# A change to a kernel

A Trainium2 kernel in Tile for eight cores. Each change is traced through the code before it is run; then its result is given, and at the end why.

## The inputs

From the reference program:

~~~python
kernel_name = 'mk_decoder_postln_d1_seqx_r4_14c534'
~~~

The reference program's inputs, by name, type and shape, before any split over the cores:

~~~text
x: bfloat16 [4, 512, 256]
ctx_1024: bfloat16 [4, 512, 256]
L0_attn_Wq: bfloat16 [256, 128]
L0_attn_Wk: bfloat16 [256, 128]
L0_attn_Wg1: bfloat16 [256, 16]
L0_attn_Wg2: bfloat16 [16, 128]
L0_attn_Wv: bfloat16 [256, 256]
L0_attn_Wg: bfloat16 [256, 256]
L0_attn_bg: bfloat16 [256]
L0_attn_Wo: bfloat16 [256, 256]
L0_xattn_W_q: bfloat16 [256, 256]
L0_xattn_W_k: bfloat16 [256, 256]
L0_xattn_W_v: bfloat16 [256, 256]
L0_xattn_W_o: bfloat16 [256, 256]
L0_xattn_b_o: bfloat16 [256]
L0_ffn_W_r: bfloat16 [256, 256]
L0_ffn_W_k: bfloat16 [256, 256]
L0_ffn_W_v: bfloat16 [256, 256]
L0_ffn_mu_r: bfloat16 [256]
L0_ffn_mu_k: bfloat16 [256]
~~~

## The kernel

This version passes the check below.

~~~python
import numpy as np
import concourse.bass as bass
import concourse.tile as tile
from concourse import mybir
from concourse.libnrt import PhysicalAddress, get_dma_mask_from_physical, logical_to_physical_core_id
BF = mybir.dt.bfloat16
F32 = mybir.dt.float32
ACTF = mybir.ActivationFunctionType
ALU = mybir.AluOpType
AX = mybir.AxisListType
GROUPS = [list(range(8))]
def input_shard_spec():
    b = (("core_a", "core_b"), None, None)
    return {"x": b, "ctx_1024": b}
def _consts():
    p = np.arange(128)
    ident = np.eye(128)
    ones = np.ones((128, 128))
    ones128 = np.full((128, 128), 1.0 / 128.0)
    later = (p[:, None] > p[None, :]).astype(np.float64)
    ind = (p[:, None] // 8 == np.arange(16)[None, :]).astype(np.float64)
    bd = (p[:, None] // 8 == np.arange(256)[None, :] // 16).astype(np.float64)
    return np.concatenate([ident, ones, ones128, later, ind, bd], axis=1)
def _np_bf16(a):
    import ml_dtypes
    return np.ascontiguousarray(a).astype(ml_dtypes.bfloat16)
def kernel(tc: tile.TileContext, ins: dict, outs: list) -> None:
    nc = tc.nc
    out = outs[0]
    cst_d = nc.inline_tensor(_np_bf16(_consts()), name="cst_tab")
    qm = (np.arange(128)[:, None] // 16 == np.arange(8)[None, :]).astype(np.float64)
    qmask_d = nc.inline_tensor(_np_bf16(np.repeat(qm[:, :, None], 128, axis=2)), name="qmask_tab")
    core = np.zeros((8, 128, 1))
    core[1::2] = 1.0
    core_d = nc.inline_tensor(core.astype(np.float32), name="core_tab")
    from contextlib import ExitStack
    V, A, G = nc.vector, nc.scalar, nc.gpsimd
    mm = nc.tensor.matmul
    with ExitStack() as es:
        sb = es.enter_context(tc.sbuf_pool(name="sb", bufs=1))
        ps2 = es.enter_context(tc.psum_pool(name="ps2", bufs=2))
        ps = es.enter_context(tc.psum_pool(name="ps", bufs=3))
        psa = es.enter_context(tc.psum_pool(name="psa", bufs=1))
        def S(shape, dt, name):
            return sb.tile(shape, dt, name=name)
        def P2(shape, name, dt=F32):
            return ps2.tile(shape, dt, name=name, tag="big")
        def P1(shape, name, dt=F32):
            return ps.tile(shape, dt, name=name, tag="one")
        def PA(shape, name, dt=F32):
            return psa.tile(shape, dt, name=name, tag="av")
        es.enter_context(tc.manual_schedule())
        todo = []
        def at(t, fn, *a):
            todo.append((t, len(todo), fn, a))
        epsc = S([128, 1], F32, "epsc")
        eps8 = S([128, 1], F32, "eps8")
        c40 = S([128, 1], F32, "c40")
        zero = S([128, 128], BF, "zero")
        wg1 = S([128, 2, 128], BF, "wg1")
        wg2 = S([128, 128], BF, "wg2")
        recv = S([128, 2], BF, "recv")
        every = [S([128, 8, 256], BF, f"every{T}") for T in range(2)]
        V.memset(wg1[:], 0.0)
        V.memset(wg2[:], 0.0)
        V.memset(epsc[:], 1e-5)
        V.memset(eps8[:], 8e-5)
        V.memset(c40[:], 40.0)
        V.memset(zero[:], 0.0)
        V.memset(recv[:], 0.0)
        x_d, c_d = ins["x"], ins["ctx_1024"]
        cst = S([128, 784], BF, "cst")
        xo = S([128, 2, 256], BF, "xo")
        xp = S([128, 2, 256], BF, "xp")
        ctx = S([128, 4, 256], BF, "ctx")
        flag = S([128, 1], F32, "flag")
        def wload(eng, name, cols, key):
            t = S([128, 2, cols], BF, name)
            eng.dma_start(out=t[:], in_=ins[key][:, :].rearrange("(n p) c -> p n c", p=128))
            return t
        def bload(eng, name, key):
            t = S([128, 256], BF, name)
            eng.dma_start(out=t[:], in_=ins[key][None, :].to_broadcast((128, 256)))
            return t
        wv = wload(nc.scalar, "wv", 256, "L0_attn_Wv")
        nc.scalar.dma_start(out=cst[:, 0:128], in_=cst_d[:, 0:128])
        nc.scalar.dma_start(out=wg1[:, :, 0:16], in_=ins["L0_attn_Wg1"][:, :].rearrange("(n p) c -> p n c", p=128))
        nc.scalar.dma_start(out=wg2[0:16, :], in_=ins["L0_attn_Wg2"][:, :])
        nc.scalar.preload_act_table_set("natural_log_exp_and_others")
        pid = nc.sync.partition_id()
        half = pid % 2
        nc.sync.dma_start(out=xo[:], in_=x_d[0, bass.ds(half * 256, 256), :].rearrange("(n p) c -> p n c", p=128))
        nc.sync.dma_start(out=xp[:], in_=x_d[0, 0:256, :].rearrange("(n p) c -> p n c", p=128))
        wk = wload(nc.sync, "wk", 128, "L0_attn_Wk")
        wq = wload(nc.sync, "wq", 128, "L0_attn_Wq")
        nc.sync.dma_start(out=flag[:], in_=core_d[bass.ds(pid, 1), :, :].rearrange("a p c -> p (a c)"))
        wg = wload(nc.sync, "wg", 256, "L0_attn_Wg")
        bg = bload(nc.sync, "bg", "L0_attn_bg")
        nc.sync.dma_start(out=ctx[:], in_=c_d[0].rearrange("(n p) c -> p n c", p=128))
        xwk = wload(nc.sync, "xwk", 256, "L0_xattn_W_k")
        xwv = wload(nc.sync, "xwv", 256, "L0_xattn_W_v")
        wo = wload(nc.sync, "wo", 256, "L0_attn_Wo")
        xwq = wload(nc.sync, "xwq", 256, "L0_xattn_W_q")
        bo = bload(nc.sync, "bo", "L0_xattn_b_o")
        xwo = wload(nc.sync, "xwo", 256, "L0_xattn_W_o")
        fwr = wload(nc.sync, "fwr", 256, "L0_ffn_W_r")
        fwk = wload(nc.sync, "fwk", 256, "L0_ffn_W_k")
        fwv = wload(nc.sync, "fwv", 256, "L0_ffn_W_v")
        mu = S([128, 2, 2], BF, "mu")
        qmask = S([128, 8, 128], BF, "qmask")
        nc.gpsimd.dma_start(out=cst[:, 128:784], in_=cst_d[:, 128:784])
        with nc.allow_non_contiguous_dma(reason="256 two-byte values each"):
            nc.gpsimd.dma_start(out=mu[:, 0, :], in_=ins["L0_ffn_mu_r"].rearrange("(n p) -> p n", p=128))
            nc.gpsimd.dma_start(out=mu[:, 1, :], in_=ins["L0_ffn_mu_k"].rearrange("(n p) -> p n", p=128))
        nc.gpsimd.dma_start(out=qmask[:], in_=qmask_d[:, :, :])
        ident = cst[:, 0:128]
        ones = cst[:, 128:256]
        ones128 = cst[:, 256:384]
        later = cst[:, 384:512]
        ind = cst[:, 512:528]
        bdm = cst[:, 528:784]
        va = S([128, 4, 16, 17], BF, "va")
        G.memset(va[:, :, :, 16:17], 1.0)
        def transpose(dst, src):
            nc.tensor.transpose(dst, src, ident)
        psum = {}
        def tsl(T):
            return slice(T * 128, (T + 1) * 128)
        def transposes(src, j, name):
            pt = psum[name] = P1([128, 2, 256], name, BF)
            for i in range(2):
                for c in range(2):
                    transpose(pt[:, c, i * 128 : (i + 1) * 128], src[:, j + i, c * 128 : (c + 1) * 128])
        wvc = S([128, 2, 256], BF, "wvc")
        wvm = S([128, 32], F32, "wvm")
        wvr = S([128, 2, 16, 16, 8], BF, "wvr")
        def head_means():
            V.tensor_reduce(wvm[:], wv[:].rearrange("p c (h v) -> p (c h) v", v=16), AX.X, ALU.add)
            V.tensor_scalar(wvm[:], wvm[:], 1.0 / 16.0, None, ALU.mult)
        def centre(c):
            V.tensor_tensor(
                wvc[:, c, :].rearrange("p (h v) -> p h v", v=16),
                wv[:, c, :].rearrange("p (h v) -> p h v", v=16),
                wvm[:, 16 * c : 16 * c + 16].unsqueeze(2).to_broadcast((128, 16, 16)),
                ALU.subtract,
            )
        def replicate(eng, c, b):
            eng.tensor_copy(
                out=wvr[:, c, 8 * b : 8 * b + 8],
                in_=wvc[:, c, :].rearrange("p (h v) -> p v h", v=16)[:, 8 * b : 8 * b + 8, :].unsqueeze(3).to_broadcast((128, 8, 16, 8)),
            )
        wg1T = S([128, 256], BF, "wg1T")
        wgg = S([128, 2, 128], BF, "wgg")
        def g1t():
            p = psum["g1"] = P1([128, 256], "g1p", BF)
            for c in range(2):
                transpose(p[:, c * 128 : (c + 1) * 128], wg1[:, c, :])
        def g12():
            p = psum["g12"] = P1([128, 2, 128], "ggp")
            for c in range(2):
                mm(p[:, c, :], lhsT=wg1T[:, c * 128 : (c + 1) * 128], rhs=wg2[:], start=True, stop=True)
        xoT = S([128, 2, 256], BF, "xoT")
        xpT = S([128, 2, 256], BF, "xpT")
        qkT = S([128, 2, 256], BF, "qkT")
        ga = S([128, 2, 128], F32, "ga")
        lown = S([128, 2, 128], F32, "lown")
        g = S([128, 2, 128], F32, "g")
        gz = S([128, 8, 128], F32, "gz")
        def lanes(name, w_, T):
            p = psum[name, T] = P1([128, 128], name)
            for c in range(2):
                mm(p[:], lhsT=w_[:, c, :], rhs=xoT[:, c, tsl(T)], start=c == 0, stop=c == 1)
        def lcopy(name, i, T):
            A.copy(out=qkT[:, i, tsl(T)], in_=psum[name, T][:])
        def gates_a(T):
            A.activation(ga[:, T, :], psum["kg", T][:], ACTF.Abs)
            A.activation(ga[:, T, :], ga[:, T, :], ACTF.Exp, scale=-1.0)
        def gates_b(T):
            A.activation(ga[:, T, :], ga[:, T, :], ACTF.Ln, bias=1.0)
        def gates_c(T):
            V.scalar_tensor_tensor(lown[:, T, :], psum["kg", T][:], 0.0, ga[:, T, :], ALU.min, ALU.subtract)
        def gates_d(T):
            A.activation(g[:, T, :], lown[:, T, :], ACTF.Exp, scale=1.0 / 16.0)
        def gates_rep():
            G.memset(gz[:, :, 0:1], 0.0)
            G.tensor_copy(out=gz[:, :, 1:128], in_=g[:, 1, 1:128].unsqueeze(1).to_broadcast((128, 8, 127)))
        vrs = S([128, 2, 2, 8, 128], BF, "vrs")
        u = S([128, 2, 2, 8, 128], BF, "u")
        st = S([128, 2, 2, 8, 128], BF, "st")
        w = S([128, 2, 2, 8, 128], BF, "w")
        def values(name, T, b, j0=0, n=8):
            vr = psum[name] = P2([128, n, 128], name)
            for j in range(n):
                for c in range(2):
                    mm(vr[:, j, :], lhsT=wvr[:, c, 8 * b + j0 + j].rearrange("p h k -> p (h k)"), rhs=xoT[:, c, tsl(T)], start=c == 0, stop=c == 1)
        def vcopy(name, T, b):
            A.copy(out=vrs[:, T, b], in_=psum[name][:])
        def umul(eng, T, b, j0=0, n=8, name=None):
            src = psum[name][:] if name else vrs[:, T, b, j0 : j0 + n]
            eng.tensor_tensor(u[:, T, b, j0 : j0 + n], src, qkT[:, 0, tsl(T)].unsqueeze(1).to_broadcast((128, n, 128)), ALU.mult)
        def wmul(eng, T, b, j0=0, n=8):
            eng.tensor_tensor(w[:, T, b, j0 : j0 + n], st[:, T, b, j0 : j0 + n], qkT[:, 1, tsl(T)].unsqueeze(1).to_broadcast((128, n, 128)), ALU.mult)
        def scan(T, b, j, n=1):
            V.tensor_tensor_scan(
                st[:, T, b, j : j + n, :].rearrange("p j f -> p (j f)"),
                g[:, T, :] if n == 1 else gz[:, 0:n, :].rearrange("p j f -> p (j f)"),
                u[:, T, b, j : j + n, :].rearrange("p j f -> p (j f)"),
                0.0,
                ALU.mult,
                ALU.add,
            )
        def scans(T, b, j0, j1):
            for j in range(j0, j1):
                scan(T, b, j)
        at(2.6, head_means)
        at(3.5, centre, 0)
        at(3.5, g1t)
        at(3.9, lambda: V.tensor_copy(out=wg1T[:], in_=psum["g1"][:]))
        at(4.0, replicate, G, 0, 0)
        at(4.1, centre, 1)
        at(4.3, g12)
        at(4.45, replicate, V, 1, 0)
        at(4.5, transposes, xo, 0, "xoTp")
        at(5.0, lambda: V.tensor_copy(out=wgg[:], in_=psum["g12"][:]))
        at(5.0, replicate, G, 0, 1)
        at(5.1, transposes, xp, 0, "xpTp")
        at(5.15, lambda: A.copy(out=xoT[:, :, 128:256], in_=psum["xoTp"][:, :, 128:256]))
        at(5.4, lambda: V.tensor_copy(out=xoT[:, :, 0:128], in_=psum["xoTp"][:, :, 0:128]))
        at(5.45, lambda: V.tensor_copy(out=xpT[:], in_=psum["xpTp"][:]))
        at(5.6, lanes, "kg", wgg, 1)
        at(5.7, lanes, "k", wk, 1)
        at(5.8, replicate, V, 1, 1)
        at(5.85, values, "vr10a", 1, 0, 0, 4)
        at(5.9, gates_a, 1)
        at(6.4, lcopy, "k", 0, 1)
        at(6.5, gates_b, 1)
        at(6.9, gates_c, 1)
        at(7.0, umul, V, 1, 0, 0, 4, "vr10a")
        at(7.1, gates_d, 1)
        at(7.3, values, "vr10b", 1, 0, 4, 4)
        at(7.5, gates_rep)
        at(7.8, scans, 1, 0, 0, 4)
        at(8.9, umul, V, 1, 0, 4, 4, "vr10b")
        at(9.7, scans, 1, 0, 4, 8)
        at(8.2, values, "vr11", 1, 1)
        at(9.1, vcopy, "vr11", 1, 1)
        at(10.0, lanes, "q", wq, 1)
        at(10.6, lcopy, "q", 1, 1)
        at(10.4, umul, G, 1, 1, 4, 4)
        at(11.1, umul, V, 1, 1, 0, 4)
        at(11.6, wmul, G, 1, 0)
        at(12.0, scan, 1, 1, 0, 4)
        at(14.0, scan, 1, 1, 4, 4)
        at(15.5, wmul, V, 1, 1)
        tm = [(1, 0), (1, 1), (0, 0)]
        gt = S([128, 3, 128], F32, "gt")
        ltok = S([128, 3, 128], BF, "ltok")
        vt = S([128, 3, 256], BF, "vt")
        er = S([128, 3, 128], F32, "er")
        kt = S([128, 3, 128], BF, "kt")
        dec = S([128, 2, 128], F32, "dec")
        qd = S([128, 3, 128], BF, "qd")
        bds = S([128, 2, 256], BF, "bds")
        def tokens(name, w_, pool):
            p = psum[name] = pool([128, 3, 128], name)
            for i, (a, n) in enumerate(tm):
                for c in range(2):
                    mm(p[:, i, :], lhsT=(xoT, xpT)[a][:, c, tsl(n)], rhs=w_[:, c, :], start=c == 0, stop=c == 1)
        def tvalues(i):
            a, n = tm[i]
            p = psum["vp%d" % i] = P1([128, 256], "vp")
            for c in range(2):
                mm(p[:], lhsT=(xoT, xpT)[a][:, c, tsl(n)], rhs=wvc[:, c, :], start=c == 0, stop=c == 1)
        def tvcopy(i):
            p = psum["vp%d" % i]
            if tm[i][0]:
                A.activation(vt[:, i, :], p[:], ACTF.Copy, scale=flag[:])
            else:
                A.copy(out=vt[:, i, :], in_=p[:])
        def tgates_a():
            A.activation(gt[:], psum["kt"][:], ACTF.Abs)
            A.activation(gt[:], gt[:], ACTF.Exp, scale=-1.0)
            A.activation(gt[:], gt[:], ACTF.Ln, bias=1.0)
        def tgates_b():
            V.scalar_tensor_tensor(ltok[:], psum["kt"][:], 0.0, gt[:], ALU.min, ALU.subtract)
        def suffix():
            rp = psum["rp"] = P1([128, 3, 128], "rp")
            mm(rp[:, 0, :], lhsT=later, rhs=ltok[:, 0, :], start=True, stop=False)
            mm(rp[:, 0, :], lhsT=ones, rhs=ltok[:, 1, :], start=False, stop=True)
            mm(rp[:, 1, :], lhsT=later, rhs=ltok[:, 1, :], start=True, stop=True)
            mm(rp[:, 2, :], lhsT=later, rhs=ltok[:, 2, :], start=True, stop=True)
        def states():
            stp = psum["st"] = P1([128, 2, 256], "stp")
            mm(stp[:, 0, :], lhsT=kt[:, 0, :], rhs=vt[:, 0, :], start=True, stop=False)
            mm(stp[:, 0, :], lhsT=kt[:, 1, :], rhs=vt[:, 1, :], start=False, stop=True)
            mm(stp[:, 1, :], lhsT=kt[:, 2, :], rhs=vt[:, 2, :], start=True, stop=True)
        def decay(T):
            V.tensor_tensor_scan(dec[:, T, :], g[:, T, :], zero[:], 1.0, ALU.mult, ALU.add)
        def qdecay():
            G.tensor_tensor(qd[:, 0:2, :], dec[:], qkT[:, 1, :].rearrange("p (t f) -> p t f", t=2), ALU.mult)
            G.tensor_scalar(qd[:, 2, :], qd[:, 1, :], dec[:, 0, 127:128], None, ALU.mult)
        at(6.9, tokens, "kt", wgg, P1)
        at(7.6, tgates_a)
        at(8.85, tgates_b)
        at(9.2, suffix)
        at(9.6, tokens, "kp", wk, PA)
        at(10.2, lambda: A.activation(er[:], psum["rp"][:], ACTF.Exp, scale=1.0 / 16.0))
        for i in range(3):
            at(10.3 + i * 0.3, tvalues, i)
            at(10.8 + i * 0.4, tvcopy, i)
        at(11.3, lambda: V.tensor_tensor(kt[:], psum["kp"][:], er[:], ALU.mult))
        at(12.2, states)
        at(13.2, lambda: V.tensor_tensor(bds[:], psum["st"][:], bdm.unsqueeze(1).to_broadcast((128, 2, 256)), ALU.mult))
        at(11.3, lanes, "kg", wgg, 0)
        at(11.4, lanes, "k", wk, 0)
        at(11.5, lanes, "q", wq, 0)
        at(11.9, gates_a, 0)
        at(12.3, gates_b, 0)
        at(12.35, lcopy, "k", 0, 0)
        at(12.36, lcopy, "q", 1, 0)
        at(12.7, gates_c, 0)
        at(12.8, gates_d, 0)
        at(13.2, decay, 1)
        at(13.4, decay, 0)
        at(13.7, qdecay)
        at(12.3, values, "vr00", 0, 0)
        at(14.3, vcopy, "vr00", 0, 0)
        at(13.5, values, "vr01", 0, 1)
        at(15.2, vcopy, "vr01", 0, 1)
        at(15.2, umul, G, 0, 0, 0, 4)
        at(16.3, umul, G, 0, 0, 4, 4)
        at(17.4, umul, G, 0, 1)
        ez = S([128, 2, 256], F32, "ez")
        zc = S([128, 2, 256], F32, "zc")
        gate = S([128, 2, 256], F32, "gate")
        def gate_mm(T):
            zp = psum["z"] = P1([128, 256], "zp")
            for c in range(2):
                mm(zp[:], lhsT=xoT[:, c, tsl(T)], rhs=wg[:, c, :], start=c == 0, stop=False)
            mm(zp[:], lhsT=ones128, rhs=bg[:], start=False, stop=True)
        def gate_a(T):
            A.activation(zc[:, T, :], psum["z"][:], ACTF.Relu, bias=c40[:])
            A.activation(ez[:, T, :], zc[:, T, :], ACTF.Exp, scale=-1.0, bias=c40[:])
        def gate_b(T):
            A.activation(ez[:, T, :], ez[:, T, :], ACTF.Ln, bias=1.0)
            A.activation(ez[:, T, :], ez[:, T, :], ACTF.Exp, scale=-1.0)
        def gate_out(T):
            V.scalar_tensor_tensor(gate[:, T, :], zc[:, T, :], 40.0, ez[:, T, :], ALU.subtract, ALU.mult)
        at(12.2, gate_mm, 1)
        at(12.9, gate_a, 1)
        at(13.7, gate_b, 1)
        at(15.45, gate_out, 1)
        at(18.9, gate_mm, 0)
        at(21.0, gate_a, 0)
        at(23.0, gate_b, 0)
        at(24.5, gate_out, 0)
        x2 = S([128, 2, 256], BF, "x2")
        x2T = S([128, 2, 260], BF, "x2T")
        x1s = S([128, 2, 256], BF, "x1s")
        qbds = S([128, 2, 2, 8, 128], BF, "qbds")
        mvs, rss = {}, {}
        def ln_stats(yp, name):
            st6 = S([128, 6], F32, name + "6")
            mvs[name] = S([128, 2], F32, name + "mv")
            V.bn_stats(out=st6[:], in_=yp)
            V.bn_aggr(out=mvs[name][:], in_=st6[:])
        def ln_rs(name):
            rs = rss[name] = S([128, 1], F32, name + "rs")
            A.activation(rs[:], mvs[name][:, 1:2], ACTF.Ln, bias=epsc[:])
            A.activation(rs[:], rs[:], ACTF.Exp, scale=-0.5)
        def ln_out(yp, name, dst):
            V.tensor_scalar(dst, yp, mvs[name][:, 0:1], rss[name][:], ALU.subtract, ALU.mult)
        def transpose_tile(src, name):
            pt = psum[name] = P1([128, 2, 128], name, BF)
            for c in range(2):
                transpose(pt[:, c, :], src[:, c * 128 : (c + 1) * 128])
        sqs = S([128, 2, 256], F32, "sqs")
        ss = S([128, 2, 16], F32, "ss")
        ogs = S([128, 2, 256], F32, "ogs")
        ogn = S([128, 2, 256], BF, "ogn")
        ogT = S([128, 2, 2, 128], BF, "ogT")
        x1T = S([128, 2, 2, 128], BF, "x1T")
        qs = S([128, 2, 2, 128], BF, "qs")
        def o_mm(T):
            op = psum["o%d" % T] = P1([128, 256], "op")
            opv = op[:].rearrange("p (h v) -> p h v", v=16)
            mm(op[:], lhsT=qd[:, T, :], rhs=bds[:, T, :], start=True, stop=False, skip_group_check=True)
            if T == 1:
                mm(op[:], lhsT=qd[:, 2, :], rhs=bds[:, 0, :], start=False, stop=False, skip_group_check=True)
            for b in range(2):
                for j in range(8):
                    mm(opv[:, :, 8 * b + j], lhsT=w[:, T, b, j, :], rhs=ind, start=False, stop=True, skip_group_check=True)
        def o_sq(T):
            op = psum["o%d" % T]
            A.activation(sqs[:, T, :], op[:], ACTF.Square)
        def o_sum(T):
            V.tensor_reduce(ss[:, T, :], sqs[:, T, :].rearrange("p (h v) -> p h v", v=16), AX.X, ALU.add)
            V.tensor_tensor(ogs[:, T, :], psum["o%d" % T][:], gate[:, T, :], ALU.mult)
        def o_rs(T):
            A.activation(ss[:, T, :], ss[:, T, :], ACTF.Ln, scale=1.0 / 16.0, bias=eps8[:])
            A.activation(ss[:, T, :], ss[:, T, :], ACTF.Exp, scale=-0.5)
        def o_norm(T):
            V.tensor_tensor(
                ogn[:, T, :].rearrange("p (h v) -> p h v", v=16),
                ogs[:, T, :].rearrange("p (h v) -> p h v", v=16),
                ss[:, T, :].unsqueeze(2).to_broadcast((128, 16, 16)),
                ALU.mult,
            )
        def y1_mm(T):
            yp = psum["y1%d" % T] = P1([128, 256], "y1")
            mm(yp[:], lhsT=ident, rhs=xo[:, T, :], start=True, stop=False)
            for c in range(2):
                mm(yp[:], lhsT=ogT[:, T, c, :], rhs=wo[:, c, :], start=False, stop=c == 1)
        def q_mm(T):
            qp = psum["q%d" % T] = P1([128, 2, 128], "qp")
            for d in range(2):
                for c in range(2):
                    mm(qp[:, d, :], lhsT=xwq[:, c, d * 128 : (d + 1) * 128], rhs=x1T[:, T, c, :], start=c == 0, stop=c == 1)
        def q_bd(T, d):
            V.tensor_tensor(qbds[:, T, d], qmask[:], qs[:, T, d, :].unsqueeze(1).to_broadcast((128, 8, 128)), ALU.mult)
        def evac(copy, dst, name):
            copy(out=dst, in_=psum[name][:])
        def tail(T, copy, times):
            n = "t%d" % T
            steps = [
                (o_mm, T),
                (o_sq, T),
                (o_sum, T),
                (o_rs, T),
                (o_norm, T),
                (transpose_tile, ogn[:, T, :], n + "og"),
                (evac, copy, ogT[:, T], n + "og"),
                (y1_mm, T),
                (lambda: ln_stats(psum["y1%d" % T][:], n + "l1"),),
                (ln_rs, n + "l1"),
                (lambda: ln_out(psum["y1%d" % T][:], n + "l1", x1s[:, T, :]),),
                (transpose_tile, x1s[:, T, :], n + "x1"),
                (evac, copy, x1T[:, T], n + "x1"),
                (q_mm, T),
                (evac, copy, qs[:, T], "q%d" % T),
                (q_bd, T, 0),
                (q_bd, T, 1),
            ]
            assert len(steps) == len(times)
            for t, (fn, *a) in zip(times, steps):
                at(t, fn, *a)
        tail(1, A.copy, [16.1, 16.7, 17.1, 17.6, 18.0, 18.5, 18.8, 19.1, 19.8, 20.4, 20.9, 21.5, 21.9, 22.2, 22.8, 23.1, 23.7])
        at(16.0, scans, 0, 0, 0, 3)
        at(18.3, scans, 0, 0, 3, 7)
        at(20.2, scan, 0, 0, 7)
        at(20.25, scan, 0, 1, 0)
        at(20.25, wmul, G, 0, 0)
        at(21.3, scans, 0, 1, 1, 6)
        at(24.3, scans, 0, 1, 6, 8)
        at(24.4, wmul, V, 0, 1)
        ctxT = S([128, 2, 512], BF, "ctxT")
        kcT = S([128, 2, 512], BF, "kcT")
        def kc_mm(d):
            p = psum["kc"] = P1([128, 512], "kcp")
            for c in range(2):
                mm(p[:], lhsT=xwk[:, c, d * 128 : (d + 1) * 128], rhs=ctxT[:, c, :], start=c == 0, stop=c == 1)
        def vc_mm(k):
            p = psum["vc%d" % k] = P1([128, 256], "vcp")
            for c in range(2):
                mm(p[:], lhsT=ctxT[:, c, k * 128 : (k + 1) * 128], rhs=xwv[:, c, :], start=c == 0, stop=c == 1)
        def vc_copy(k):
            A.copy(out=va[:, k, :, 0:16], in_=psum["vc%d" % k][:].rearrange("p (h v) -> p h v", v=16))
        for i, j in enumerate((0, 2)):
            at(14.6 + i * 0.1, transposes, ctx, j, "ctxTp%d" % i)
            at(15.9 + i * 0.1, lambda j=j, i=i: A.copy(out=ctxT[:, :, j * 128 : (j + 2) * 128], in_=psum["ctxTp%d" % i][:]))
        for d in range(2):
            at((16.5, 17.5)[d], kc_mm, d)
            at((17.2, 18.2)[d], lambda d=d: A.copy(out=kcT[:, d, :], in_=psum["kc"][:]))
        for k in range(4):
            at((17.9, 18.55, 19.4, 20.3)[k], vc_mm, k)
            at((18.3, 19.2, 19.9, 20.5)[k], vc_copy, k)
        muf = S([128, 2, 2], F32, "muf")
        omu = S([128, 2, 2], F32, "omu")
        wmix = S([128, 2, 2, 2, 256], BF, "wmix")
        wvT = S([128, 2, 256], BF, "wvT")
        fT = S([128, 2, 2, 256], BF, "fT")
        def mu_prep():
            G.tensor_copy(out=muf[:], in_=mu[:])
            G.tensor_scalar(omu[:], muf[:], -1.0, 1.0, ALU.mult, ALU.add)
        def f_tr(i, wf):
            pt = psum["f%d" % i] = P1([128, 2, 256], "fwt", BF)
            for d in range(2):
                for c in range(2):
                    transpose(pt[:, c, d * 128 : (d + 1) * 128], wf[:, d, c * 128 : (c + 1) * 128])
        def f_scale(i):
            for c in range(2):
                G.tensor_scalar(wmix[:, i, 0, c, :], fT[:, i, c, :], muf[:, i, c : c + 1], None, ALU.mult)
                G.tensor_scalar(wmix[:, i, 1, c, :], fT[:, i, c, :], omu[:, i, c : c + 1], None, ALU.mult)
        at(24.0, mu_prep)
        for i, wf in ((0, fwr), (1, fwk), (2, fwv)):
            t = (28.0, 29.5, 31.0)[i]
            at(t, f_tr, i, wf)
            at(t + 0.3, evac, V.tensor_copy, fT[:, i] if i < 2 else wvT[:], "f%d" % i)
            if i < 2:
                at(t + 0.7, f_scale, i)
        units = [(T, d, k) for T in (1, 0) for d in range(2) for k in range(4)]
        pts = {}
        def scores(n):
            T, d, k = units[n]
            scp = psum["s%d" % n] = P2([128, 8, 128], "scp")
            for hh in range(2):
                mm(scp[:, 4 * hh : 4 * hh + 4, :], lhsT=kcT[:, d, k * 128 : (k + 1) * 128], rhs=qbds[:, T, d, 4 * hh : 4 * hh + 4, :], start=True, stop=True)
        def expo(n):
            pts[n] = sb.tile([128, 8, 128], BF, name="pt", tag="pt", bufs=4)
            A.activation(pts[n][:], psum["s%d" % n][:], ACTF.Exp, scale=0.25)
        def av(n):
            T, d, k = units[n]
            if d + k == 0:
                psum["av%d" % T] = PA([128, 16, 17], "av")
            for h in range(8):
                mm(psum["av%d" % T][:, 8 * d + h, :], lhsT=pts[n][:, h, :], rhs=va[:, k, 8 * d + h, :], start=d + k + h == 0, stop=k == 3, skip_group_check=True)
        E1, E0 = 25.0, 34.5
        for n in range(16):
            t = E1 + 0.95 * n if n < 8 else E0 + 0.95 * (n - 8)
            at(t, expo, n)
            at(t - 0.9, scores, n)
            at(t + 0.95, av, n)
        tail(0, V.tensor_copy, [25.7, 26.3, 26.6, 27.2, 27.6, 28.1, 28.4, 28.7, 29.3, 29.8, 30.3, 30.9, 31.2, 31.4, 32.0, 32.4, 33.0])
        mbd = S([128, 2, 8, 16], BF, "mbd")
        pq = S([128, 2, 512], BF, "pq")
        nmax = S([128, 1], BF, "nmax")
        safe_f = S([1, 1], F32, "safe_f")
        safe = S([1, 1], mybir.dt.int32, "safe")
        reg = {}
        def m_mm():
            p = psum["m"] = P1([128, 2, 8, 16], "mq")
            for d in range(2):
                for c in range(2):
                    blk = xwq[:, c, d * 128 : (d + 1) * 128]
                    mm(p[:, d].rearrange("p h v -> p (h v)"), lhsT=blk, rhs=blk, start=c == 0, stop=c == 1)
        def m_mask():
            V.tensor_tensor(mbd[:], psum["m"][:], qmask[:, :, 0:16].unsqueeze(1).to_broadcast((128, 2, 8, 16)), ALU.mult)
        def kn_mm(d):
            p = psum["kn"] = P1([128, 512], "kn")
            mm(p[:], lhsT=mbd[:, d].rearrange("p h v -> p (h v)"), rhs=kcT[:, d, :], start=True, stop=True)
        def kn_mul(d):
            V.tensor_tensor(pq[:, d, :], psum["kn"][:], kcT[:, d, :], ALU.mult)
        def kn_sum():
            p = psum["n2"] = P1([128, 4, 2, 8], "n2")
            for k in range(4):
                for d in range(2):
                    mm(p[:, k, d, :], lhsT=pq[:, d, k * 128 : (k + 1) * 128], rhs=qmask[:, :, 0], start=True, stop=True)
        def kn_max():
            V.tensor_reduce(nmax[:], psum["n2"][:].rearrange("p k d h -> p (k d h)"), AX.X, ALU.max)
        def kn_t():
            p = psum["nt"] = P1([1, 128], "nt")
            mm(p[:], lhsT=nmax[:], rhs=ident, start=True, stop=True)
        def kn_cmp():
            V.tensor_reduce(safe_f[:], psum["nt"][:], AX.X, ALU.max)
            V.tensor_scalar(safe[:], safe_f[:], 324.0, None, ALU.is_le)
        ENG = (mybir.EngineType.PE, mybir.EngineType.Activation, mybir.EngineType.DVE)
        def kn_load():
            reg["safe"] = nc.values_load(safe[0:1, 0:1], engines=ENG, min_val=0, max_val=1, skip_runtime_bounds_check_because="a comparison's result")
        at(26.4, m_mm)
        at(27.25, m_mask)
        at(27.4, kn_mm, 0)
        at(28.2, kn_mul, 0)
        at(28.9, kn_mm, 1)
        at(29.8, kn_mul, 1)
        at(30.5, kn_sum)
        at(30.7, kn_max)
        at(31.3, kn_t)
        at(31.6, kn_cmp)
        at(32.5, kn_load)
        negm = S([128, 128], BF, "negm")
        negmT = S([128, 128], BF, "negmT")
        mrow = S([128, 16], F32, "mrow")
        mbk = S([128, 2, 8, 128], BF, "mbk")
        def exact(T):
            pool = P1 if T else P2
            for d in range(2):
                for h in range(8):
                    p = pool([128, 512], "qk")
                    mm(p[:], lhsT=qbds[:, T, d, h, :], rhs=kcT[:, d, :], start=True, stop=True)
                    V.tensor_reduce(mrow[:, 8 * d + h : 8 * d + h + 1], p[:], AX.X, ALU.max)
            V.memset(negm[:], 0.0)
            V.tensor_scalar(negm[:, 0:16], mrow[:], -1.0, None, ALU.mult)
            p = pool([128, 128], "nm", BF)
            transpose(p[:], negm[:])
            V.tensor_copy(out=negmT[:], in_=p[:])
            for d in range(2):
                V.tensor_tensor(
                    mbk[:, d],
                    negmT[:].unsqueeze(1).to_broadcast((128, 8, 128)),
                    ident[:, 8 * d : 8 * d + 8].unsqueeze(2).to_broadcast((128, 8, 128)),
                    ALU.mult,
                )
            for d in range(2):
                for k in range(4):
                    for hh in range(2):
                        p = pool([128, 4, 128], "sx")
                        mm(p[:], lhsT=kcT[:, d, k * 128 : (k + 1) * 128], rhs=qbds[:, T, d, 4 * hh : 4 * hh + 4, :], start=True, stop=False)
                        mm(p[:], lhsT=ones, rhs=mbk[:, d, 4 * hh : 4 * hh + 4, :], start=False, stop=True)
                        pt = sb.tile([128, 4, 128], BF, name="px", tag="px", bufs=2)
                        A.activation(pt[:], p[:], ACTF.Exp, scale=0.25)
                        for h in range(4):
                            hd = 8 * d + 4 * hh + h
                            mm(psum["av%d" % T][:, hd, :], lhsT=pt[:, h, :], rhs=va[:, k, hd, :], start=d + k + hh + h == 0, stop=k == 3, skip_group_check=True)
        def guard(T):
            with tc.If(reg["safe"] == 0, preferred_fallthrough_block=False):
                exact(T)
        at(E0 - 0.3, guard, 1)
        at(E0 + 0.95 * 8 + 0.25, guard, 0)
        at_ = S([128, 2, 256], BF, "at")
        atT = S([128, 2, 2, 128], BF, "atT")
        rc = S([128, 2, 16], F32, "rc")
        def a_norm(T):
            avp = psum["av%d" % T]
            V.reciprocal(rc[:, T, :], avp[:, :, 16])
            V.tensor_tensor(at_[:, T, :].rearrange("p (h v) -> p h v", v=16), avp[:, :, 0:16], rc[:, T, :].unsqueeze(2).to_broadcast((128, 16, 16)), ALU.mult)
        def y2_a(T):
            y2 = psum["y2%d" % T] = P1([128, 256], "y2")
            mm(y2[:], lhsT=ident, rhs=x1s[:, T, :], start=True, stop=False)
            mm(y2[:], lhsT=ones128, rhs=bo[:], start=False, stop=False)
        def y2_b(T):
            for c in range(2):
                mm(psum["y2%d" % T][:], lhsT=atT[:, T, c, :], rhs=xwo[:, c, :], start=False, stop=c == 1)
        def finish(T, times):
            n = "t%d" % T
            steps = [
                (a_norm, T),
                (transpose_tile, at_[:, T, :], n + "at"),
                (evac, V.tensor_copy, atT[:, T], n + "at"),
                (y2_a, T),
                (y2_b, T),
                (lambda: ln_stats(psum["y2%d" % T][:], n + "l2"),),
                (ln_rs, n + "l2"),
                (lambda: ln_out(psum["y2%d" % T][:], n + "l2", x2[:, T, :]),),
                (transpose_tile, x2[:, T, :], n + "x2"),
                (evac, V.tensor_copy, x2T[:, :, 1 + T * 128 : 129 + T * 128], n + "x2"),
            ]
            assert len(steps) == len(times)
            for t, (fn, *a) in zip(times, steps):
                at(t, fn, *a)
        finish(1, [34.3, 35.0, 35.3, 35.4, 36.0, 36.5, 37.2, 37.7, 38.2, 38.5])
        E = E0 + 0.95 * 8
        finish(0, [E + 0.5, E + 1.2, E + 1.5, E - 0.4, E + 1.7, E + 2.3, E + 3.0, E + 3.4, E + 4.0, E + 4.3])
        x3 = [S([128, 256], BF, f"x3{T}") for T in range(2)]
        er_ = S([128, 2, 256], F32, "er_")
        kr = S([128, 2, 2, 128], BF, "kr")
        ka = S([128, 2, 2, 128], BF, "ka")
        y3 = S([128, 2, 256], F32, "y3")
        def cols(T, i, lo=0, hi=128):
            return slice(1 - i + T * 128 + lo, 1 - i + T * 128 + hi)
        def f_tiles(T):
            if T:
                p = P1([128, 512], "frk")
                psum["r1"], psum["k1"] = p[:, 0:256], p[:, 256:512].rearrange("p (d f) -> p d f", d=2)
            else:
                psum["r0"], psum["k0"] = P2([128, 256], "fr")[:], P2([128, 2, 128], "fk")[:]
        def r_mm(T, i, start):
            p = psum["r%d" % T]
            for c in range(2):
                mm(p, lhsT=x2T[:, c, cols(T, i)], rhs=wmix[:, 0, i, c, :], start=start and c == 0, stop=i == 1, skip_group_check=True)
        def k_mm(T, i, lo, hi, start=False):
            p = psum["k%d" % T]
            for d in range(2):
                for c in range(2):
                    mm(p[:, d, lo:hi], lhsT=wmix[:, 1, i, c, d * 128 : (d + 1) * 128], rhs=x2T[:, c, cols(T, i, lo, hi)], start=start and d + c == 0, stop=i == 1, skip_group_check=True)
        def f_relu(T):
            A.activation(kr[:, T], psum["k%d" % T], ACTF.Relu)
        def f_square(T):
            V.tensor_tensor(ka[:, T], kr[:, T], kr[:, T], ALU.mult)
        def sig_a(T):
            A.activation(er_[:, T, :], psum["r%d" % T], ACTF.Exp, scale=-1.0)
        def sig_b(T):
            V.tensor_scalar(er_[:, T, :], er_[:, T, :], 1e18, 1.0, ALU.min, ALU.add)
        def sig_c(T):
            A.activation(er_[:, T, :], er_[:, T, :], ACTF.Ln)
            A.activation(er_[:, T, :], er_[:, T, :], ACTF.Exp, scale=-1.0)
        def o3_mm(T):
            fp = psum["fo%d" % T] = (PA if T else P1)([128, 256], "fo")
            for d in range(2):
                mm(fp[:], lhsT=ka[:, T, d, :], rhs=wvT[:, d, :], start=d == 0, stop=d == 1)
        def y3_a(T):
            V.tensor_tensor(y3[:, T, :], psum["fo%d" % T][:], er_[:, T, :], ALU.mult)
            V.tensor_tensor(y3[:, T, :], y3[:, T, :], x2[:, T, :], ALU.add)
            ln_stats(y3[:, T, :], "t%dl3" % T)
        def y3_b(T):
            ln_out(y3[:, T, :], "t%dl3" % T, x3[T][:])
        at(39.0, f_tiles, 1)
        at(39.0, r_mm, 1, 0, True)
        at(39.5, k_mm, 1, 0, 0, 128)
        at(40.0, k_mm, 1, 1, 1, 128)
        F = E + 4.6
        at(F - 0.5, lambda: V.tensor_copy(out=x2T[:, :, 0], in_=recv[:]))
        at(F, r_mm, 1, 1, False)
        at(F + 0.1, k_mm, 1, 1, 0, 1)
        at(F + 0.2, f_tiles, 0)
        at(F + 0.3, r_mm, 0, 0, True)
        at(F + 0.4, r_mm, 0, 1, False)
        at(F + 0.5, k_mm, 0, 0, 0, 128, True)
        at(F + 0.6, k_mm, 0, 1, 0, 128)
        at(F + 0.4, f_relu, 1)
        at(F + 0.5, f_square, 1)
        at(F + 0.7, sig_a, 1)
        at(F + 0.8, sig_b, 1)
        at(F + 0.9, sig_a, 0)
        at(F + 0.95, sig_b, 0)
        at(F + 1.0, sig_c, 1)
        at(F + 1.3, o3_mm, 1)
        at(F + 2.0, f_relu, 0)
        at(F + 2.2, f_square, 0)
        at(F + 2.3, sig_c, 0)
        at(F + 2.4, y3_a, 1)
        at(F + 2.5, o3_mm, 0)
        at(F + 3.0, ln_rs, "t1l3")
        at(F + 3.1, y3_b, 1)
        at(F + 3.2, y3_a, 0)
        at(F + 4.2, ln_rs, "t0l3")
        at(F + 4.5, y3_b, 0)
        lastc = S([128, 2], BF, "lastc")
        def phys(arm, r):
            return logical_to_physical_core_id(arm.logical - arm.logical % 8 + r, arm.node_id_4)
        def send(arm, to, dst, src, sem):
            me = phys(arm, arm.logical % 8)
            pa = PhysicalAddress.from_phys(phys(arm, to), node_id=arm.node_id_4)
            cc.remote_dma(dst, src, remote_sem=sem, pid=pa.pnc, routing_id=pa.rid, dma_engine_mask=get_dma_mask_from_physical(me, phys(arm, to)))
        def incs(arm, senders, to):
            return sum(get_dma_mask_from_physical(phys(arm, r), phys(arm, to)).bit_count() for r in senders)
        ov = out[:, :, :].rearrange("b (h t p) c -> t p (b h) c", h=2, p=128)
        def exchange_last():
            G.tensor_copy(out=lastc[:], in_=x2T[:, :, 256])
            for arm in tc.SwitchCoreId([mybir.EngineType.Pool]):
                r = arm.logical % 8
                if r % 2 == 0:
                    send(arm, r + 1, recv[:], lastc[:], cc.sems[0])
                else:
                    cc.wait_inc(cc.sems[0], incs(arm, [r - 1], r), acquire=[recv[:]])
        def gather(T):
            for arm in tc.SwitchCoreId([mybir.EngineType.Pool, mybir.EngineType.SP]):
                r = arm.logical % 8
                if r:
                    send(arm, 0, every[T][:, r, :], x3[T][:], cc.sems[1 + T])
                else:
                    nc.sync.dma_start(out=ov[T, :, 0, :], in_=x3[T][:])
                    cc.wait_inc(cc.sems[1 + T], incs(arm, range(1, 8), 0), acquire=[every[T][:]])
                    nc.sync.dma_start(out=ov[T, :, 1:8, :], in_=every[T][:, 1:8, :])
        at(38.7, exchange_last)
        at(F + 4.6, gather, 1)
        at(F + 6.1, gather, 0)
        cc = es.enter_context(tc.collective(replica_groups=GROUPS, shared_outs=[recv[:], every[0][:], every[1][:]], sems=3))
        for t, i, fn, a in sorted(todo, key=lambda e: e[:2]):
            fn(*a)
~~~

## The check

Each version is built for the chip and then run in the instruction-level simulator with its race detector on. The run must end, and the outputs must be finite and agree with the reference within bounds. A version can fail by a data race, a semaphore race, a deadlock, NaN or inf, wrong values, a read of memory that it has not written, or a refusal by the build. The simulator fills memory that was never written with NaN and refuses most reads of bytes that still belong to an earlier tile. Tile gives a tile its slot at its first write; tiles of one tag take their slots in the order in which the code first writes them, while other ready work may be reordered; a deadlock over slots is found when the kernel is built.

## Change 1, to the kernel above

~~~diff
--- before.py
+++ after.py
@@ -53,9 +53,9 @@
         todo = []
         def at(t, fn, *a):
             todo.append((t, len(todo), fn, a))
-        epsc = S([128, 1], F32, "epsc")
-        eps8 = S([128, 1], F32, "eps8")
         c40 = S([128, 1], F32, "c40")
+        mhalf = S([128, 16], F32, "mhalf")
+        G.memset(mhalf[:], -0.5)
         zero = S([128, 128], BF, "zero")
         wg1 = S([128, 2, 128], BF, "wg1")
         wg2 = S([128, 128], BF, "wg2")
@@ -63,8 +63,6 @@
         every = [S([128, 8, 256], BF, f"every{T}") for T in range(2)]
         V.memset(wg1[:], 0.0)
         V.memset(wg2[:], 0.0)
-        V.memset(epsc[:], 1e-5)
-        V.memset(eps8[:], 8e-5)
         V.memset(c40[:], 40.0)
         V.memset(zero[:], 0.0)
         V.memset(recv[:], 0.0)
@@ -247,11 +245,11 @@
         at(10.0, lanes, "q", wq, 1)
         at(10.6, lcopy, "q", 1, 1)
         at(10.4, umul, G, 1, 1, 4, 4)
-        at(11.1, umul, V, 1, 1, 0, 4)
-        at(11.6, wmul, G, 1, 0)
-        at(12.0, scan, 1, 1, 0, 4)
-        at(14.0, scan, 1, 1, 4, 4)
-        at(15.5, wmul, V, 1, 1)
+        at(11.5, umul, G, 1, 1, 0, 4)
+        at(12.8, wmul, G, 1, 0)
+        at(14.9, scan, 1, 1, 0, 4)
+        at(12.4, scan, 1, 1, 4, 4)
+        at(16.0, wmul, V, 1, 1)
         tm = [(1, 0), (1, 1), (0, 0)]
         gt = S([128, 3, 128], F32, "gt")
         ltok = S([128, 3, 128], BF, "ltok")
@@ -297,8 +295,8 @@
         def decay(T):
             V.tensor_tensor_scan(dec[:, T, :], g[:, T, :], zero[:], 1.0, ALU.mult, ALU.add)
         def qdecay():
-            G.tensor_tensor(qd[:, 0:2, :], dec[:], qkT[:, 1, :].rearrange("p (t f) -> p t f", t=2), ALU.mult)
-            G.tensor_scalar(qd[:, 2, :], qd[:, 1, :], dec[:, 0, 127:128], None, ALU.mult)
+            for T in (1, 0):
+                G.tensor_tensor(qd[:, T, :], dec[:, T, :], qkT[:, 1, tsl(T)], ALU.mult)
         at(6.9, tokens, "kt", wgg, P1)
         at(7.6, tgates_a)
         at(8.85, tgates_b)
@@ -308,9 +306,9 @@
         for i in range(3):
             at(10.3 + i * 0.3, tvalues, i)
             at(10.8 + i * 0.4, tvcopy, i)
-        at(11.3, lambda: V.tensor_tensor(kt[:], psum["kp"][:], er[:], ALU.mult))
+        at(12.0, lambda: V.tensor_tensor(kt[:], psum["kp"][:], er[:], ALU.mult))
         at(12.2, states)
-        at(13.2, lambda: V.tensor_tensor(bds[:], psum["st"][:], bdm.unsqueeze(1).to_broadcast((128, 2, 256)), ALU.mult))
+        at(13.5, lambda: V.tensor_tensor(bds[:], psum["st"][:], bdm.unsqueeze(1).to_broadcast((128, 2, 256)), ALU.mult))
         at(11.3, lanes, "kg", wgg, 0)
         at(11.4, lanes, "k", wk, 0)
         at(11.5, lanes, "q", wq, 0)
@@ -320,16 +318,18 @@
         at(12.36, lcopy, "q", 1, 0)
         at(12.7, gates_c, 0)
         at(12.8, gates_d, 0)
-        at(13.2, decay, 1)
-        at(13.4, decay, 0)
-        at(13.7, qdecay)
+        at(14.0, decay, 1)
+        at(14.1, decay, 0)
+        at(14.2, qdecay)
+        at(15.85, lambda: A.activation(qd[:, 2, :], qd[:, 1, :], ACTF.Copy, scale=dec[:, 0, 127:128]))
         at(12.3, values, "vr00", 0, 0)
-        at(14.3, vcopy, "vr00", 0, 0)
+        at(15.0, vcopy, "vr00", 0, 0)
         at(13.5, values, "vr01", 0, 1)
-        at(15.2, vcopy, "vr01", 0, 1)
-        at(15.2, umul, G, 0, 0, 0, 4)
-        at(16.3, umul, G, 0, 0, 4, 4)
-        at(17.4, umul, G, 0, 1)
+        at(17.3, vcopy, "vr01", 0, 1)
+        at(16.0, umul, G, 0, 0, 0, 4)
+        at(17.95, umul, G, 0, 0, 4, 4)
+        at(19.0, umul, G, 0, 1, 0, 4)
+        at(20.35, umul, G, 0, 1, 4, 4)
         ez = S([128, 2, 256], F32, "ez")
         zc = S([128, 2, 256], F32, "zc")
         gate = S([128, 2, 256], F32, "gate")
@@ -348,12 +348,12 @@
             V.scalar_tensor_tensor(gate[:, T, :], zc[:, T, :], 40.0, ez[:, T, :], ALU.subtract, ALU.mult)
         at(12.2, gate_mm, 1)
         at(12.9, gate_a, 1)
-        at(13.7, gate_b, 1)
-        at(15.45, gate_out, 1)
-        at(18.9, gate_mm, 0)
-        at(21.0, gate_a, 0)
-        at(23.0, gate_b, 0)
-        at(24.5, gate_out, 0)
+        at(16.15, gate_b, 1)
+        at(16.8, gate_out, 1)
+        at(21.6, gate_mm, 0)
+        at(22.9, gate_a, 0)
+        at(24.0, gate_b, 0)
+        at(25.8, gate_out, 0)
         x2 = S([128, 2, 256], BF, "x2")
         x2T = S([128, 2, 260], BF, "x2T")
         x1s = S([128, 2, 256], BF, "x1s")
@@ -364,10 +364,10 @@
             mvs[name] = S([128, 2], F32, name + "mv")
             V.bn_stats(out=st6[:], in_=yp)
             V.bn_aggr(out=mvs[name][:], in_=st6[:])
+            V.tensor_scalar(mvs[name][:, 1:2], mvs[name][:, 1:2], 1e-5, None, ALU.add)
         def ln_rs(name):
             rs = rss[name] = S([128, 1], F32, name + "rs")
-            A.activation(rs[:], mvs[name][:, 1:2], ACTF.Ln, bias=epsc[:])
-            A.activation(rs[:], rs[:], ACTF.Exp, scale=-0.5)
+            G.tensor_tensor(rs[:], mvs[name][:, 1:2], mhalf[:, 0:1], ALU.pow)
         def ln_out(yp, name, dst):
             V.tensor_scalar(dst, yp, mvs[name][:, 0:1], rss[name][:], ALU.subtract, ALU.mult)
         def transpose_tile(src, name):
@@ -395,10 +395,10 @@
             A.activation(sqs[:, T, :], op[:], ACTF.Square)
         def o_sum(T):
             V.tensor_reduce(ss[:, T, :], sqs[:, T, :].rearrange("p (h v) -> p h v", v=16), AX.X, ALU.add)
-            V.tensor_tensor(ogs[:, T, :], psum["o%d" % T][:], gate[:, T, :], ALU.mult)
+            V.tensor_scalar(ss[:, T, :], ss[:, T, :], 16 * 8e-5, None, ALU.add)
+            V.scalar_tensor_tensor(ogs[:, T, :], psum["o%d" % T][:], 4.0, gate[:, T, :], ALU.mult, ALU.mult)
         def o_rs(T):
-            A.activation(ss[:, T, :], ss[:, T, :], ACTF.Ln, scale=1.0 / 16.0, bias=eps8[:])
-            A.activation(ss[:, T, :], ss[:, T, :], ACTF.Exp, scale=-0.5)
+            G.tensor_tensor(ss[:, T, :], ss[:, T, :], mhalf[:], ALU.pow)
         def o_norm(T):
             V.tensor_tensor(
                 ogn[:, T, :].rearrange("p (h v) -> p h v", v=16),
@@ -444,15 +444,15 @@
             assert len(steps) == len(times)
             for t, (fn, *a) in zip(times, steps):
                 at(t, fn, *a)
-        tail(1, A.copy, [16.1, 16.7, 17.1, 17.6, 18.0, 18.5, 18.8, 19.1, 19.8, 20.4, 20.9, 21.5, 21.9, 22.2, 22.8, 23.1, 23.7])
-        at(16.0, scans, 0, 0, 0, 3)
-        at(18.3, scans, 0, 0, 3, 7)
-        at(20.2, scan, 0, 0, 7)
-        at(20.25, scan, 0, 1, 0)
-        at(20.25, wmul, G, 0, 0)
-        at(21.3, scans, 0, 1, 1, 6)
-        at(24.3, scans, 0, 1, 6, 8)
-        at(24.4, wmul, V, 0, 1)
+        tail(1, A.copy, [16.7, 17.0, 17.3, 17.65, 18.0, 18.4, 18.7, 19.0, 19.6, 20.1, 20.4, 21.0, 21.3, 21.6, 22.0, 22.3, 22.9])
+        at(17.7, scan, 0, 0, 0)
+        at(18.4, scans, 0, 0, 1, 5)
+        at(20.1, scan, 0, 0, 5)
+        at(20.9, scans, 0, 0, 6, 8)
+        at(21.5, scans, 0, 1, 0, 2)
+        at(21.5, wmul, G, 0, 0)
+        at(23.5, scans, 0, 1, 2, 8)
+        at(25.6, wmul, V, 0, 1)
         ctxT = S([128, 2, 512], BF, "ctxT")
         kcT = S([128, 2, 512], BF, "kcT")
         def kc_mm(d):
@@ -467,13 +467,13 @@
             A.copy(out=va[:, k, :, 0:16], in_=psum["vc%d" % k][:].rearrange("p (h v) -> p h v", v=16))
         for i, j in enumerate((0, 2)):
             at(14.6 + i * 0.1, transposes, ctx, j, "ctxTp%d" % i)
-            at(15.9 + i * 0.1, lambda j=j, i=i: A.copy(out=ctxT[:, :, j * 128 : (j + 2) * 128], in_=psum["ctxTp%d" % i][:]))
+            at((18.2, 18.95)[i], lambda j=j, i=i: A.copy(out=ctxT[:, :, j * 128 : (j + 2) * 128], in_=psum["ctxTp%d" % i][:]))
         for d in range(2):
-            at((16.5, 17.5)[d], kc_mm, d)
-            at((17.2, 18.2)[d], lambda d=d: A.copy(out=kcT[:, d, :], in_=psum["kc"][:]))
+            at((19.45, 20.15)[d], kc_mm, d)
+            at((20.1, 20.6)[d], lambda d=d: A.copy(out=kcT[:, d, :], in_=psum["kc"][:]))
         for k in range(4):
-            at((17.9, 18.55, 19.4, 20.3)[k], vc_mm, k)
-            at((18.3, 19.2, 19.9, 20.5)[k], vc_copy, k)
+            at((20.8, 21.7, 22.1, 22.5)[k], vc_mm, k)
+            at((21.5, 22.3, 22.55, 22.8)[k], vc_copy, k)
         muf = S([128, 2, 2], F32, "muf")
         omu = S([128, 2, 2], F32, "omu")
         wmix = S([128, 2, 2, 2, 256], BF, "wmix")
@@ -489,11 +489,11 @@
                     transpose(pt[:, c, d * 128 : (d + 1) * 128], wf[:, d, c * 128 : (c + 1) * 128])
         def f_scale(i):
             for c in range(2):
-                G.tensor_scalar(wmix[:, i, 0, c, :], fT[:, i, c, :], muf[:, i, c : c + 1], None, ALU.mult)
-                G.tensor_scalar(wmix[:, i, 1, c, :], fT[:, i, c, :], omu[:, i, c : c + 1], None, ALU.mult)
+                V.tensor_scalar(wmix[:, i, 0, c, :], fT[:, i, c, :], muf[:, i, c : c + 1], None, ALU.mult)
+                V.tensor_scalar(wmix[:, i, 1, c, :], fT[:, i, c, :], omu[:, i, c : c + 1], None, ALU.mult)
         at(24.0, mu_prep)
         for i, wf in ((0, fwr), (1, fwk), (2, fwv)):
-            t = (28.0, 29.5, 31.0)[i]
+            t = (35.6, 36.4, 40.0)[i]
             at(t, f_tr, i, wf)
             at(t + 0.3, evac, V.tensor_copy, fT[:, i] if i < 2 else wvT[:], "f%d" % i)
             if i < 2:
@@ -506,7 +506,7 @@
             for hh in range(2):
                 mm(scp[:, 4 * hh : 4 * hh + 4, :], lhsT=kcT[:, d, k * 128 : (k + 1) * 128], rhs=qbds[:, T, d, 4 * hh : 4 * hh + 4, :], start=True, stop=True)
         def expo(n):
-            pts[n] = sb.tile([128, 8, 128], BF, name="pt", tag="pt", bufs=4)
+            pts[n] = sb.tile([128, 8, 128], BF, name="pt", tag="pt", bufs=6)
             A.activation(pts[n][:], psum["s%d" % n][:], ACTF.Exp, scale=0.25)
         def av(n):
             T, d, k = units[n]
@@ -514,13 +514,13 @@
                 psum["av%d" % T] = PA([128, 16, 17], "av")
             for h in range(8):
                 mm(psum["av%d" % T][:, 8 * d + h, :], lhsT=pts[n][:, h, :], rhs=va[:, k, 8 * d + h, :], start=d + k + h == 0, stop=k == 3, skip_group_check=True)
-        E1, E0 = 25.0, 34.5
+        E1, E0 = 23.9, 33.0
         for n in range(16):
             t = E1 + 0.95 * n if n < 8 else E0 + 0.95 * (n - 8)
             at(t, expo, n)
             at(t - 0.9, scores, n)
-            at(t + 0.95, av, n)
-        tail(0, V.tensor_copy, [25.7, 26.3, 26.6, 27.2, 27.6, 28.1, 28.4, 28.7, 29.3, 29.8, 30.3, 30.9, 31.2, 31.4, 32.0, 32.4, 33.0])
+            at(t + 0.95 if n < 8 else max(t + 0.95, 36.7 + 0.01 * n), av, n)
+        tail(0, V.tensor_copy, [26.4, 26.6, 26.9, 27.6, 27.9, 28.3, 28.5, 28.7, 29.1, 29.6, 29.9, 30.4, 30.6, 30.9, 31.2, 31.5, 32.1])
         mbd = S([128, 2, 8, 16], BF, "mbd")
         pq = S([128, 2, 512], BF, "pq")
         nmax = S([128, 1], BF, "nmax")
@@ -556,17 +556,17 @@
         ENG = (mybir.EngineType.PE, mybir.EngineType.Activation, mybir.EngineType.DVE)
         def kn_load():
             reg["safe"] = nc.values_load(safe[0:1, 0:1], engines=ENG, min_val=0, max_val=1, skip_runtime_bounds_check_because="a comparison's result")
-        at(26.4, m_mm)
-        at(27.25, m_mask)
-        at(27.4, kn_mm, 0)
-        at(28.2, kn_mul, 0)
-        at(28.9, kn_mm, 1)
-        at(29.8, kn_mul, 1)
-        at(30.5, kn_sum)
-        at(30.7, kn_max)
-        at(31.3, kn_t)
-        at(31.6, kn_cmp)
-        at(32.5, kn_load)
+        at(27.4, m_mm)
+        at(28.05, m_mask)
+        at(32.0, kn_mm, 0)
+        at(32.7, kn_mul, 0)
+        at(32.9, kn_mm, 1)
+        at(33.4, kn_mul, 1)
+        at(34.0, kn_sum)
+        at(34.3, kn_max)
+        at(34.6, kn_t)
+        at(34.8, kn_cmp)
+        at(35.2, kn_load)
         negm = S([128, 128], BF, "negm")
         negmT = S([128, 128], BF, "negmT")
         mrow = S([128, 16], F32, "mrow")
@@ -604,7 +604,7 @@
         def guard(T):
             with tc.If(reg["safe"] == 0, preferred_fallthrough_block=False):
                 exact(T)
-        at(E0 - 0.3, guard, 1)
+        at(36.2, guard, 1)
         at(E0 + 0.95 * 8 + 0.25, guard, 0)
         at_ = S([128, 2, 256], BF, "at")
         atT = S([128, 2, 2, 128], BF, "atT")
@@ -637,7 +637,7 @@
             assert len(steps) == len(times)
             for t, (fn, *a) in zip(times, steps):
                 at(t, fn, *a)
-        finish(1, [34.3, 35.0, 35.3, 35.4, 36.0, 36.5, 37.2, 37.7, 38.2, 38.5])
+        finish(1, [36.3, 37.0, 37.3, 37.4, 37.7, 38.2, 38.7, 39.0, 39.6, 39.8])
         E = E0 + 0.95 * 8
         finish(0, [E + 0.5, E + 1.2, E + 1.5, E - 0.4, E + 1.7, E + 2.3, E + 3.0, E + 3.4, E + 4.0, E + 4.3])
         x3 = [S([128, 256], BF, f"x3{T}") for T in range(2)]
@@ -683,10 +683,10 @@
             ln_stats(y3[:, T, :], "t%dl3" % T)
         def y3_b(T):
             ln_out(y3[:, T, :], "t%dl3" % T, x3[T][:])
-        at(39.0, f_tiles, 1)
-        at(39.0, r_mm, 1, 0, True)
-        at(39.5, k_mm, 1, 0, 0, 128)
-        at(40.0, k_mm, 1, 1, 1, 128)
+        at(40.3, f_tiles, 1)
+        at(40.3, r_mm, 1, 0, True)
+        at(40.4, k_mm, 1, 0, 0, 128)
+        at(40.5, k_mm, 1, 1, 1, 128)
         F = E + 4.6
         at(F - 0.5, lambda: V.tensor_copy(out=x2T[:, :, 0], in_=recv[:]))
         at(F, r_mm, 1, 1, False)
@@ -741,7 +741,7 @@
                     nc.sync.dma_start(out=ov[T, :, 0, :], in_=x3[T][:])
                     cc.wait_inc(cc.sems[1 + T], incs(arm, range(1, 8), 0), acquire=[every[T][:]])
                     nc.sync.dma_start(out=ov[T, :, 1:8, :], in_=every[T][:, 1:8, :])
-        at(38.7, exchange_last)
+        at(40.1, exchange_last)
         at(F + 4.6, gather, 1)
         at(F + 6.1, gather, 0)
         cc = es.enter_context(tc.collective(replica_groups=GROUPS, shared_outs=[recv[:], every[0][:], every[1][:]], sems=3))
~~~

### Trace

1. The diff, hunk by hunk.
 - Setup: `epsc` and `eps8` go; `mhalf` [128,16] F32 is filled with -0.5 by `G.memset`.
 - Tile 1: a `umul` of the second value half moves from V to G (11.5); `wmul`, the two `scan` calls and the V `wmul` get new times.
 - `qdecay` becomes a loop over T; `qd[:, 2, :]` becomes an `A.activation` Copy at 15.85.
 - `kt` moves to 12.0, `bds` to 13.5, the decays to 14.0 and 14.1.
 - `vcopy`, the tile 0 `umul` calls (the last is split) and the gate steps move.
 - `ln_stats` adds 1e-5; `ln_rs` and `o_rs` become `ALU.pow` on G; `ogs` is scaled by 4.
 - Both tails, the tile 0 scans, the context steps, `f_scale` (now on V), tag "pt" (`bufs=6`), E1, E0, `av`, the bound check, `guard(1)`, `finish(1)`, `f_tiles(1)` and `exchange_last` move.

2. Removed names. `epsc` stood only in `ln_rs` and `eps8` only in `o_rs`, and both uses are replaced. `mhalf` is filled in full before any `at` entry is issued. No unwritten read here.

3. Arithmetic. Before: (ss/16 + 8e-5)^-0.5 = 4·(ss + 16·8e-5)^-0.5. After: `16 * 8e-5` is added to `ss`, pow gives the root, and `ogs` carries 4.0, so the product `ogs * ss` is the same. The layer norm gives (var + 1e-5)^-0.5. Both bases are positive, so pow yields no NaN.

4. Is the pow operand set legal on G? `ss`, `mvs`, `mhalf` and `rs` are all F32 SBUF tiles, and the pow operands have shapes [128,16] or [128,1]; the Trainium skill's PSUM page says GpSimd cannot touch PSUM, and none of these is in PSUM. The Trainium skill does not say which ALU functions GpSimd takes. Nothing printed refuses it; a small doubt stays. The other G additions (`umul` without `name`) read `vrs`, which is in SBUF.

5. Tile 1, program order. `vcopy` vr11 9.1; G `umul` of j 4..7 at 10.4 and j 0..3 at 11.5; `scan` 4..7 at 12.4 and 0..3 at 14.9; V `wmul` 16.0. Each scan follows its own half of `u`. `wmul` G (1,0) at 12.8 follows scans at 9.7 and `lcopy` q at 10.6. `gz` was filled at 7.5. `o_mm(1)` at 16.7 has w, `bds` (13.5), `qd` 0 and 1 (14.2) and 2 (15.85). The Copy reads `dec[:, 0, 127:128]`, an F32 [128,1] pointer written at 14.1, and computes the old product.

6. Tile 0. vr00 copy 15.0, `umul` 16.0 and 17.95; scan j=0 at 17.7, j=1..4 at 18.4 (j=4 needs 17.95: earlier), j=5 at 20.1, 6..7 at 20.9. vr01 copy 17.3, `umul` 19.0 and 20.35; scans 0..1 at 21.5, 2..7 at 23.5. `wmul` G (0,0) at 21.5 comes after st(0,0) is complete; `wmul` V at 25.6; `o_mm(0)` 26.4. `gate_out` runs at 16.8 and 25.8, before `o_sum` at 17.3 and 26.9. No read overtakes its writer.

7. Can tag "one" (3 slots) lock? Lifetimes at the dense places:
 - 11.5: vp2 (to 11.6), kg0 (12.7), k0 (12.35) are live when q0 is written; stp and z follow at 12.2. The releasers are ACT copies and a V op, none of which needs the waiting PE work. `kt`, now at 12.0, needs only `kp` and `er`. V reaches `gates_c` after the scan at 12.4, which needs only G's 10.4 multiply. The waits resolve.
 - 16.7: ctxTp0 (18.2), ctxTp1 (18.95), o1 (17.3): three. og1 at 18.4 finds o1 and ctxTp0 gone; y1 at 19.0 finds ctxTp1 gone.
 - 19.45 to 21.0: y1 (to 20.4), kc, then vc0 and x1: at most three.
 - 21.6 to 22.8: z (22.9), q1 (22.0), vc1 (22.3): three; vc2 at 22.1 and vc3 at 22.5 each follow a release.
 - 40.0 to 40.3: f2 (its copy at 40.3 is queued before `f_tiles`), y20 (to 44.0), frk: three; at0 at 41.8 takes f2's slot; x2 at 44.6 follows y20.
 No cycle. `psum["z"]`, `"kc"` and `"kn"` are each read before they are rebound (20.1 before 20.15; 32.7 before 32.9).

8. Tags "big", "av" and "pt". vr00 lives 12.3 to 15.0, vr01 13.5 to 17.3, the first scores 23.0. `scores(n)` comes at t-0.9, just after `expo(n-1)`. "av": kp ends 12.0, av1 ends with `a_norm(1)` at 36.3, av0 starts at 36.78. "pt": exponentials 8..11 wait until `av` at 36.78 to 36.81; at most five tiles are live of six, 4 KiB more SBUF. `av(15)` at 40.6 precedes `guard(0)` at 40.85.

9. Does `guard(1)` at 36.2 meet anything half done? `reg["safe"]` is loaded at 35.2, after `kn_cmp` 34.8. Unit 12's scores (35.9) hold a "big" slot, but `exact(1)` takes P1, whose f0 was released at 35.9. `exact(1)` rewrites av1 after `av(7)` at 31.5 and before `a_norm`. Sound.

10. Attention inputs: kcT ends 20.6; qbds T=1 at 22.3 and 22.9, before 23.0; T=0 at 31.5 for `scores(8)` at 32.1; `va` ends 22.8, before 24.85. The mix: `f_scale` at 36.3 and 37.1, `muf` from 24.0, first use 40.3. `V.tensor_scalar` takes F32 [P,1] pointers on SBUF tiles.

11. Exchange and G. `exchange_last` at 40.1 follows the x2T copy at 39.8. Pool now also carries `ln_rs` at 43.6 behind the wait on odd cores. Even cores send without a `cc.wait_inc`, so that wait ends. `gather(1)` at 49.8 follows the last `ln_rs` at 49.4, so core 0's Pool wait blocks no power. Semaphores and their counts are untouched.

12. Both tails list 17 times and `finish(1)` lists 10, so the asserts hold. The riskiest new access is the in-place `G.tensor_tensor(ss[:, T, :], ss[:, T, :], mhalf[:], ALU.pow)`; its inputs come from `o_sum` on V, ordered by Tile's tracking, and from the early memset. What remains is only whether pow builds on that engine. The forecast is a pass.

Verdict before the run: it passes the check (chance of passing: 86 in 100).

### Result

The version passed the check.

## Why change 1 passed

A near version deadlocked:

~~~text
concourse.bass_interp.DeadlockException: Deadlock detected!
Tile av_746 (needed by I-747, InstMatmult from kernel.py::516) is waiting for a slot of tag 'av' (without tag= or offset=, a tile's tag is its name) of pool 'psa' (bufs=1); all of that tag's slots are held by av_575.
If the tiles on a line above must be live at the same time, raise bufs= for their tag or give some of them another tag.
Core 0, ins I-748, InstMatmult from kernel.py::516 deadlocked waiting for instruction I-747, InstMatmult from kernel.py::516 to start in instruction I-748
[cut]
~~~

From that version to this one:

~~~diff
--- before.py
+++ after.py
@@ -507,5 +507,5 @@
                 mm(scp[:, 4 * hh : 4 * hh + 4, :], lhsT=kcT[:, d, k * 128 : (k + 1) * 128], rhs=qbds[:, T, d, 4 * hh : 4 * hh + 4, :], start=True, stop=True)
         def expo(n):
-            pts[n] = sb.tile([128, 8, 128], BF, name="pt", tag="pt", bufs=4)
+            pts[n] = sb.tile([128, 8, 128], BF, name="pt", tag="pt", bufs=6)
             A.activation(pts[n][:], psum["s%d" % n][:], ACTF.Exp, scale=0.25)
         def av(n):
@@ -520,5 +520,5 @@
             at(t, expo, n)
             at(t - 0.9, scores, n)
-            at(t + 0.95, av, n)
+            at(t + 0.95 if n < 8 else max(t + 0.95, 36.7 + 0.01 * n), av, n)
         tail(0, V.tensor_copy, [26.4, 26.6, 26.9, 27.6, 27.9, 28.3, 28.5, 28.7, 29.1, 29.6, 29.9, 30.4, 30.6, 30.9, 31.2, 31.5, 32.1])
         mbd = S([128, 2, 8, 16], BF, "mbd")
~~~

It holds because the single slot of tag "av" (pool `psa`, bufs=1) passes from av1 to av0 only after av1's last accesses. `guard(1)` is issued at 36.2 and `a_norm(1)` at 36.3. With `max(t + 0.95, 36.7 + 0.01 * n)`, `av(8)`, which first writes av0, goes out at 36.78.

The near version had plain `t + 0.95`, which puts `av(8)` at 33.0 + 0.95 = 33.95. The message shows av_746 waiting for the only "av" slot, held by av_575. These are av0 and av1: only `av(n)` names a tile "av" (the other tiles of the tag are named "kp" and "fo"), and `units` takes T=1 first. It also shows I-748 waiting for I-747 to start.

From the code, the release cannot come. `kn_sum` (34.0) and `kn_t` (34.6) are matmuls behind `av(8)` on the tensor queue. `kn_max` (34.3) on V waits for `kn_sum`, and `a_norm(1)` comes later on V. `guard(1)`, whose arm writes av1, also sits behind.

In the passing kernel before the change, E0 = 34.5 put `av(8)` at 35.45, after `guard(1)` at 34.2 and `a_norm(1)` at 34.3.

The deciding rule, one slot for two tiles written in code order, is from the code and the message. The build rejects it, so no program reaches a chip.

The trace in hindsight. The forecast was right; step 8 decided it with "av1 ends with `a_norm(1)` at 36.3, av0 starts at 36.78".

Step 8, "at most five tiles are live of six", is true but loose: in issue order it is four. Tiles 8 to 11 are live, and `av(8)` (36.78) precedes `expo(12)` (36.8).

Step 11, "behind the wait on odd cores" and "core 0's Pool wait": `cc.wait_inc` by default executes nothing and holds no engine. Accesses to the `acquire=` buffers wait: the `recv` copy into `x2T`, and the store of `every[T]`. Its finding that the powers are not blocked stands.

Step 4's doubt about `ALU.pow` on G is settled for the build and simulator. A chip run is not shown.

To carry over. When a retimed schedule brings a second tile's first write forward in a one-slot tag, check that it is issued after the first tile's last reader, and that nothing this reader waits for is queued behind that write.
